# A change to a kernel

A Trainium2 kernel in raw Bass. Each change is traced through the code before it is run; then its result is given, and at the end why.

## The inputs

The reference program's inputs, by name, type and shape:

~~~text
x: float32 [8, 128, 256]
ctx_2048: float32 [8, 128, 256]
L0_xattn_wq: float32 [256, 2048]
L0_xattn_wk: float32 [256, 512]
L0_xattn_wv: float32 [256, 512]
L0_xattn_wo: float32 [2048, 256]
L0_xattn_wk_ctx: float32 [256, 512]
L0_xattn_wv_ctx: float32 [256, 512]
L0_xattn_q_norm_w: float32 [128]
L0_xattn_k_norm_w: float32 [128]
L0_ffn_gate: float32 [8, 256]
L0_ffn_expert_bias: float32 [8]
L0_ffn_w1: float32 [8, 128, 256]
L0_ffn_w2: float32 [8, 256, 128]
L0_ffn_w3: float32 [8, 128, 256]
L0_ffn_shared_w1: float32 [128, 256]
L0_ffn_shared_w2: float32 [256, 128]
L0_ffn_shared_w3: float32 [128, 256]
~~~

## The kernel

This version passes the check below. Parts that the changes do not touch are left out, as marked.

~~~python
from contextlib import ExitStack
import concourse.bass as bass
from concourse import mybir
ALU = mybir.AluOpType
ACT = mybir.ActivationFunctionType
AX_X = mybir.AxisListType.X
F32 = mybir.dt.float32
BF16 = mybir.dt.bfloat16
FP16 = mybir.dt.float16
P = 128
ROPE_THETA = 10000.0
LN_EPS = 1e-5
RMS_EPS = 1e-6
MASKED = -1e30
X_SCALE = 2.0 ** 8
W_SCALE = 2.0 ** 8
# ... lines 17 to 22 left out
XW = X_SCALE * W_SCALE
# ... lines 24 to 32 left out
def xattn_moe_kernel(nc, x, ctx, wq, wk, wv, wo, wk_ctx, wv_ctx, q_norm_w, k_norm_w,
                     gate, expert_bias, w1, w2, w3, sh_w1, sh_w2, sh_w3, cos, sin_signed, out):
    B, L, D = x.shape
    DC = D // P
# ... lines 37 to 39 left out
    E, HID, _ = w1.shape
    TOP_K = 2
    GW = R * P
    NT = 2
    TT = B // NT
    TV = TT // 2
    assert L == P and HID == P and G == 4 and DC == 2 and GW == 512
    with ExitStack() as stack:
        def sb(name, shape, dt=F32):
            return stack.enter_context(nc.sbuf_tensor(name, shape, dt))
        def sem(name):
            return stack.enter_context(nc.semaphore(name))
        x_all = sb("x_all", [P, B, D])
# ... lines 53 to 77 left out
        ident = sb("ident", [P, P])
# ... lines 79 to 87 left out
        scale_w = sb("scale_w", [P, 1])
# ... lines 89 to 110 left out
        wvc_lo = sb("wvc_lo", [P, DC, G * P], FP16)
# ... lines 112 to 126 left out
        qT_hi = sb("qT_hi", [P, GW], FP16)
        qT_lo = sb("qT_lo", [P, GW], FP16)
# ... lines 129 to 133 left out
        kT_hi = sb("kT_hi", [P, G, 2, P], FP16)
        kT_lo = sb("kT_lo", [P, G, 2, P], FP16)
        v_hi = sb("v_hi", [P, 2, G * P], FP16)
        v_lo = sb("v_lo", [P, 2, G * P], FP16)
# ... lines 138 to 142 left out
        pT_hi = sb("pT_hi", [P, 2, GW], FP16)
        pT_lo = sb("pT_lo", [P, 2, GW], FP16)
        oT_hi = sb("oT_hi", [P, G, GW], FP16)
        oT_lo = sb("oT_lo", [P, G, GW], FP16)
        w1_32 = sb("w1_32", [P, E, D])
        w3_32 = w1_32
        w1_b = sb("w1_b", [P, E, D], BF16)
        w3_b = sb("w3_b", [P, E, D], BF16)
        w2_b = sb("w2_b", [P, E, DC, HID], BF16)
# ... lines 152 to 167 stand in the diff
        key = sb("key", [P, B, E])
        ahead = sb("ahead", [P, B, E, E])
# ... lines 170 to 173 left out
        silu_s = spare[:, 0:512]
        hid_s = spare[:, 512:1024]
# ... lines 176 to 178 left out
        xb = [h.bitcast(BF16).rearrange("p (c t d) -> p c t d", c=DC, t=TT) for h in xb_homes]
# ... lines 180 to 182 left out
        hid_e = wk32[:].rearrange("p c n -> p (c n)")[:, 0:512].bitcast(BF16).rearrange("p (a t) -> p a t", a=2)
        proj = [stack.enter_context(nc.psum_tensor(f"proj{i}", [P, 512], F32)) for i in range(2)]
        turn = stack.enter_context(nc.psum_tensor("turn", [P, 512], F32))
        sc_ps = stack.enter_context(nc.psum_tensor("sc_ps", [P, R, 2 * P], F32))
        pt_ps = stack.enter_context(nc.psum_tensor("pt_ps", [P, 2, 512], F32))
        o_ps = stack.enter_context(nc.psum_tensor("o_ps", [P, 512], F32))
# ... lines 189 to 203 left out
        d_sh = sem("d_sh")
        d_out = sem("d_out")
# ... lines 206 to 286 left out
        l2_aggr = sem("l2_aggr")
        l2_var = sem("l2_var")
# ... lines 289 to 298 stand in the diff
        g_step = sem("g_step")
        sh_up = sem("sh_up")
        sh_silu = sem("sh_silu")
        sh_hid = sem("sh_hid")
# ... lines 303 to 312 left out
        y_added = sem("y_added")
        def flat(ap):
            return ap.rearrange("p a b -> p (a b)")
        sc_a, sc_b = flat(sc_ps[:, 0:2, :]), flat(sc_ps[:, 2:4, :])
# ... lines 317 to 319 left out
        shared_banks = (o_ps[:], turn[:])
        gate_ps = (proj[1][:, 0:TT * E], turn[:, 0:TT * E])
        xn2_banks = (proj[1][:], turn[:], sc_a, sc_b)
        half_e = (slice(0, E // 2), slice(E // 2, E))
# ... lines 324 to 326 left out
        def tile_of(k, t):
            n, e = k // E, k % E
            return (xb[k % NB][:, :, t, :], xn2_all[:, n * TT + t, :].rearrange("p (c d) -> p c d", c=DC),
                    weight[:, n * TT + t, e:e + 1])
        block = stack.enter_context(nc.Block())
        quarter_heads = H // 4
        own_wo = slice(2 * quarter_heads, H)
# ... lines 334 to 336 left out
        def _(sp):
            xt = x.rearrange("b l d -> l b d")
            sp.dma_start(x_all[:, 0:1, :], xt[:, 0:1, :]).then_inc(d_x0, 16)
# ... lines 340 to 347 left out
            for g in range(G):
                cols = slice(g * GW, (g + 1) * GW)
                sp.dma_start(wq32[:, :, cols], parts(wq)[:, :, cols]).then_inc(d_wq[g], 16)
                if g == 1:
                    sp.dma_start(wvc[:], parts(wv_ctx)).then_inc(d_wvc, 16)
# ... lines 353 to 360 stand in the diff
            sp.wait_ge(in_turned, 1)
            sp.dma_start(ctx_b[:], ctx[1, :, :]).then_inc(d_ctx, 16)
            sp.wait_ge(w_lo, G + 1)
            sp.dma_start(wo32, parts(wo)).then_inc(d_wo, 16)
            def turn_up(dst, src):
                for half in half_e:
                    sp.dma_start_transpose(dst[:, half].rearrange("p e c n -> p (e c) n"),
                                           src[:, half].rearrange("p e d -> p (e d)")).then_inc(d_wT, 16)
            def turn_down():
                for half in half_e:
                    sp.dma_start_transpose(w2T[:, half].rearrange("p e (c q) -> p (e c) q", c=DC),
                                           w2_b[:, half].rearrange("p e c n -> p (e c n)")).then_inc(d_wT, 16)
            for b in range(B - 1):
# ... lines 374 to 394 left out
                                 w2.rearrange("e (c p) h -> p (e c) h", p=P)).then_inc(d_w2, 16)
                    turn_up(w3T, w3_b)
# ... lines 397 to 412 stand in the diff
            def copy(out_, in_, scale=1.0):
                return nc.scalar.activation(out_, in_, ACT.Copy, scale=scale)
            act.wait_ge(c_zero, 1)
            copy(warm[:], scale_x[:])
            def split_high(src, dst):
                copy(dst, src, W_SCALE).then_inc(w_hi, 1)
            def ln_high(nb):
# ... lines 420 to 422 left out
                elif not isinstance(nb, int) or nb:
                    act.wait_ge(d_xT, 16 * (nb - 1))
                copy(x_hi, xs[:]).then_inc(ln_hi, 1)
            def in_copies(nb):
                act.wait_ge(in_turned, nb + 1)
                copy(xT[:].rearrange("p a c t -> p (a c t)"), turn[:, 0:256].bitcast(FP16)).then_inc(xT_ready, 1)
                copy(flat(cT[:]), turn[:, 256:512], CW).then_inc(cT_ready, 1)
            def ctx_high(nb):
# ... lines 431 to 433 left out
                copy(c16[:, 0], ctx_b[:], C_SCALE).then_inc(c_high, 1)
            def wc_split(i):
                src, dst = ((wkc, wkc_hi), (wvc, wvc_hi[:]))[i]
# ... lines 437 to 439 left out
                copy(dst, src[:], W_SCALE).then_inc(wc_high, 1)
            def squares(bank, dst, junk, made, count, scale, signal):
                act.wait_ge(made, count)
                for h in range(4):
                    head = slice(h * P, (h + 1) * P)
                    last = nc.scalar.activation(junk[:, head], bank[:, head], ACT.Square, scale=scale,
                                                accum_out=dst[:, h:h + 1])
                last.then_inc(signal, 1)
            def kc_squares(nb):
                seen(act, kc_mean, nb)
                squares(turn, kc_ss, kc_junk, kc_proj, nb + 1, float(P) ** -0.5, kc_sq)
            def k_squares(nb):
                seen(act, k_mean, nb)
                squares(proj[1], k_ss, k_junk, k_t12, nb + 1, float(P) ** -0.5, k_sq)
# ... lines 454 to 457 left out
            def q_copy(b, g):
                act.wait_ge(q_turned, G * b + g + 1)
                copy(qT_hi[:], turn[:], Q_SCALE / XW).then_inc(q_high, 1)
            def kc_scale(nb):
                act.wait_ge(kc_root, nb + 1)
                seen(act, kc_turned, nb)
                for g in range(G):
                    cols = slice(g * P, (g + 1) * P)
                    last = copy(kc_n[:, cols], turn[:, cols], kc_r[:, g:g + 1])
                last.then_inc(kc_norm, 1)
            def kc_copy(nb):
                act.wait_ge(kc_turned, nb + 1)
                copy(kT_hi[:, :, 0, :], turn[:].rearrange("p (g t) -> p g t", g=G), kw_scaled[:]).then_inc(kc_high, 1)
            def k_copy(nb):
                act.wait_ge(k_turned, nb + 1)
                copy(kT_hi[:, :, 1, :], proj[0][:].rearrange("p (g t) -> p g t", g=G), K_SCALE).then_inc(k_high, 1)
            def vc_copy(b):
                act.wait_ge(vc_proj, b + 1)
                seen(act, pv_done, G * b)
                copy(v_hi[:, 0, :], proj[1][:], V_SCALE / CW).then_inc(vc_high, 1)
            def v_copy(b):
                act.wait_ge(v_proj, b + 1)
                seen(act, pv_done, G * b)
                copy(v_hi[:, 1, :], turn[:], V_SCALE / XW).then_inc(v_high, 1)
            def exps(b, g, between=()):
# ... lines 483 to 485 left out
                for h in range(R):
# ... lines 487 to 489 left out
                    last = nc.scalar.activation(probs[:, h, :], sc_ps[:, h, :], ACT.Exp, bias=nbias[:, h:h + 1],
                                                scale=q_r[:, g, h:h + 1], accum_out=den[:, h:h + 1])
# ... lines 492 to 494 left out
            def p_copy(u):
                act.wait_ge(p_turned, u + 1)
                for a in range(2):
                    copy(pT_hi[:, a, :], pt_ps[:, a, :], P_SCALE).then_inc(p_high, 1)
            def o_copy(u, g):
                act.wait_ge(pv_done, u + 1)
                copy(oT_hi[:, g, :], o_ps[:], O_SCALE / (P_SCALE * V_SCALE)).then_inc(o_high, 1)
            def wo_split(i):
                act.wait_ge(*((d_wo, 16) if i < 2 else (wo_scaled, 1)))
                heads = slice(i * quarter_heads, (i + 1) * quarter_heads)
# ... lines 505 to 512 stand in the diff
            split_high(wk32[:], wk_hi[:])
            act.wait_ge(d_wq[0], 16)
# ... lines 515 to 520 left out
            copy(kw_scaled[:], kw_col[:], K_SCALE).then_inc(c_kw, 1)
# ... lines 522 to 536 left out
            def row(b, first, last):
                for g in range(G):
                    u = G * b + g
                    if ahead_of(b, g, 1, last):
                        q_copy(*ahead_of(b, g, 1, last))
                    if g == 1 and first:
                        ln_high(b + 1)
                    if g or not first:
                        p_copy(u - 1)
                    exps(b, g, (kc_copy, k_copy) if g == 3 and not last else ())
                    if g == 1 and not first and not last:
                        ln_high(b + 1)
                    if g == 2 and not last:
                        kc_squares(b + 1)
                    if ahead_of(b, g, 2, last):
                        q_squares(*ahead_of(b, g, 2, last))
                    if first and g == 3:
                        wo_split(3)
                    if g == 0:
                        v_copy(b)
                    if (g or not first) and not (g == 3 and last):
                        o_copy(u - 1, (g - 1) % G)
                    if g == 2 and not last:
                        kc_scale(b + 1)
# ... lines 561 to 567 stand in the diff
                        vc_copy(b)
                    if g == 0 and not last:
                        ctx_high(b + 1)
                    if first and g == 1:
                        wo_split(0)
                        wo_split(1)
                    if first and g == 2:
                        wo_split(2)
            row(0, True, False)
# ... lines 577 to 589 stand in the diff
                    token_turned(act, k - NB)
                dst, src, w = tile_of(k, 0)
                copy(dst, src, w).then_inc(e_scaled3, 1)
            def e_act(k):
                act.wait_ge(e_up, k + 1)
                if k >= 2:
                    act.wait_ge(e_hid, k - 1)
# ... lines 597 to 603 stand in the diff
            o_copy(G * B - 1, G - 1)
            for k in range(LEAD - 1):
                e_scale(k)
# ... lines 607 to 613 stand in the diff
            for k in range(E * NT):
                e_act(k)
                if k + LEAD < E * NT:
# ... lines 617 to 622 left out
        def _(pool):
            nc.gpsimd.memset(ident[:], 0.0)
# ... lines 625 to 628 left out
            nc.gpsimd.memset(eps_k[:], RMS_EPS * XW ** 2)
            nc.gpsimd.memset(eps_kc[:], RMS_EPS * CW ** 2)
            nc.gpsimd.memset(eps_ln[:], LN_EPS)
            nc.gpsimd.memset(scale_x[:], X_SCALE)
            nc.gpsimd.memset(scale_w[:], W_SCALE)
            nc.gpsimd.memset(power[:], -0.5).then_inc(c_zero, 1)
            pool.wait_ge(c_zero, 1)
            for m in (ident, ident16, identb):
# ... lines 637 to 650 left out
            def ln_root(nb):
# ... lines 652 to 654 left out
                nc.gpsimd.tensor_tensor(ln_rs[:], ln_r1[:], scale_x[:], ALU.mult).then_inc(ln_rstd, 1)
            def ln_low(nb):
# ... lines 657 to 661 left out
                nc.gpsimd.tensor_tensor(x_lo, xs[:], x_hi, ALU.subtract).then_inc(ln_lo, 1)
# ... lines 663 to 671 left out
            def k_scale(nb):
# ... lines 673 to 675 left out
                nc.gpsimd.tensor_tensor(k_rot[:].rearrange("p (g d) -> p g d", g=G),
                                        k_sum[:].rearrange("p (g d) -> p g d", g=G),
                                        k_r[:].unsqueeze(2).broadcast_to([P, G, P]), ALU.mult).then_inc(k_norm, 1)
# ... lines 679 to 691 left out
            for w, c, s in ((kw_sb, k_cos, k_sin), (qw_sb, q_cos, q_sin)):
                nc.gpsimd.tensor_tensor(c[:], cos_sb[:], w[:], ALU.mult)
                nc.gpsimd.tensor_tensor(s[:, 0:HW], sin_sb[:, 0:HW], w[:, HW:P], ALU.mult)
                nc.gpsimd.tensor_tensor(s[:, HW:P], sin_sb[:, HW:P], w[:, 0:HW], ALU.mult).then_inc(c_tab, 1)
# ... lines 696 to 706 left out
            def row(b, first, last, cast=None):
                for g in range(G):
                    if g == 1 and not last:
                        ln_low(b + 1)
                    if (g in (0, 3) or first) and ahead_of(b, g, 2, last):
                        q_add(*ahead_of(b, g, 2, last))
                    if g == 0 and first:
                        ln_root(b + 1)
                    if g == 2 and not last:
                        kc_roots(b + 1)
                    if ahead_of(b, g, 2, last):
                        if g in (1, 2) and not first:
                            q_add(*ahead_of(b, g, 2, last))
                        if g != 2:
                            q_roots(*ahead_of(b, g, 2, last))
                    if g == 0 and not first and not last:
                        ln_root(b + 1)
                    if g == 1 and not first:
                        l2_root(b - 1)
                    if g == 2 and not last:
                        k_roots(b + 1)
                        k_scale(b + 1)
                        q_roots(b + 1, 0)
                    if first and g == 1:
                        pool.wait_ge(d_wo, 16)
                        nc.gpsimd.tensor_tensor(wo32[:, own_wo, :], wo32[:, own_wo, :],
                                                scale_w[:].unsqueeze(2).broadcast_to([P, H // 2, D]),
                                                ALU.mult).then_inc(wo_scaled, 1)
                    if first and g == 3:
                        pool.wait_ge(wo_high, 4)
                        nc.gpsimd.tensor_tensor(wo_lo[:, own_wo, :], wo32[:, own_wo, :], wo_hi[:, own_wo, :],
                                                ALU.subtract).then_inc(wo_low2, 1)
                    if cast:
                        for i in cast_slots[g]:
                            cast(i)
            row(0, True, False)
            cast_slots = ((0,), (1,), (), (2, 3))
            quarter = E // 4
            w2_32 = w1_32[:].rearrange("p e (c h) -> p e c h", c=DC)
            def cast_to(dst, src, loaded, signal):
                def quarter_cast(i):
                    if i == 0:
                        pool.wait_ge(loaded, 16)
                    e = slice(i * quarter, (i + 1) * quarter)
                    nc.gpsimd.tensor_copy(dst[:, e], src[:, e]).then_inc(signal, 1)
                return quarter_cast
# ... lines 753 to 759 stand in the diff
                n, e = k // E, k % E
                pool.wait_ge(g_weight, n + 1)
                if k >= NB:
                    token_turned(pool, k - NB)
                tiles = slice(n * TT + TV, (n + 1) * TT)
                nc.gpsimd.tensor_tensor(xb[k % NB][:, :, TV:TT, :].rearrange("p c t d -> p t c d"),
                                        xn2_all[:, tiles, :].rearrange("p t (c d) -> p t c d", c=DC),
                                        weight[:, tiles, e:e + 1].unsqueeze(3).broadcast_to([P, TT - TV, DC, P]),
                                        ALU.mult).then_inc(e_scaled2, 1)
# ... lines 769 to 772 left out
            for k in range(3, E * NT):
                e_scale(k)
        @block.vector
        def _(dve):
            def ln_stats(nb):
                dve.wait_ge(d_x0 if isinstance(nb, int) and nb == 0 else d_x, 16)
                nc.vector.bn_stats(ln_st[:], x_all[:, nb, :]).then_inc(ln_stat, 1)
            def ln_gather(nb):
                nc.vector.bn_aggr(ln_mv[:], ln_st[:]).then_inc(ln_aggr, 1)
            def ln_scale(nb):
                dve.wait_ge(ln_rstd, nb + 1)
                seen(dve, ln_lo, nb)
                nc.vector.tensor_scalar(xs[:], x_all[:, nb, :], ln_mv[:, 0:1], ln_rs[:, 0:1],
                                        ALU.subtract, ALU.mult).then_inc(ln_xs, 1)
            def split_low(src, hi, lo, made):
                dve.wait_ge(w_hi, made)
                nc.vector.scalar_tensor_tensor(out=lo, in0=src, scalar=W_SCALE, in1=hi, op0=ALU.mult,
                                               op1=ALU.subtract).then_inc(w_lo, 1)
            def rotate(bank, t1, t2, c, s, signal):
                v = bank[:].rearrange("p (h d) -> p h d", d=P)
                halves = bank[:].rearrange("p (h s d) -> p h s d", s=2, d=P // 2)
                nc.vector.tensor_tensor(t1[:].rearrange("p (h d) -> p h d", d=P), v,
                                        c[:].unsqueeze(1).broadcast_to([P, 4, P]), ALU.mult)
                nc.vector.tensor_tensor(
                    t2[:].rearrange("p (h s d) -> p h s d", s=2, d=P // 2), halves[:, :, ::-1, :],
                    s[:].rearrange("p (s d) -> p s d", s=2).unsqueeze(1).broadcast_to([P, 4, 2, P // 2]),
                    ALU.mult).then_inc(signal, 1)
            def low(lo, src, scale, hi):
                return nc.vector.scalar_tensor_tensor(out=lo, in0=src, scalar=scale, in1=hi, op0=ALU.mult,
                                                      op1=ALU.subtract)
            def ctx_low(nb):
                dve.wait_ge(c_high, nb)
                low(c16[:, 1], ctx_b[:], C_SCALE, c16[:, 0]).then_inc(c_low16, 1)
            def wc_split(i):
                src, hi, lo = ((wkc, wkc_hi, wkc_lo), (wvc, wvc_hi[:], wvc_lo[:]))[i]
                dve.wait_ge(wc_high, i + 1)
                low(lo, src[:], W_SCALE, hi).then_inc(wc_low, 1)
# ... lines 810 to 817 left out
            def q_low(b, g):
                dve.wait_ge(q_high, G * b + g + 1)
                low(qT_lo[:], turn[:], Q_SCALE / XW, qT_hi[:]).then_inc(q_ready, 1)
            def vc_low(b):
                dve.wait_ge(vc_high, b + 1)
                low(v_lo[:, 0, :], proj[1][:], V_SCALE / CW, v_hi[:, 0, :]).then_inc(vc_ready, 1)
            def v_low(b):
                dve.wait_ge(v_high, b + 1)
                low(v_lo[:, 1, :], turn[:], V_SCALE / XW, v_hi[:, 1, :]).then_inc(v_ready, 1)
            def o_low(u, g):
                dve.wait_ge(o_high, u + 1)
                low(oT_lo[:, g, :], o_ps[:], O_SCALE / (P_SCALE * V_SCALE), oT_hi[:, g, :]).then_inc(o_ready, 1)
            def wo_split(i):
                dve.wait_ge(wo_high, i + 1)
                heads = slice(i * quarter_heads, (i + 1) * quarter_heads)
                low(wo_lo[:, heads, :], wo32[:, heads, :], W_SCALE, wo_hi[:, heads, :]).then_inc(wo_low, 1)
# ... lines 834 to 841 left out
            def q_turn(b, g):
# ... lines 843 to 845 left out
                rotate(proj[g % 2], q_t1, q_t2, q_cos, q_sin, q_t12)
            def scores_max(b, g):
# ... lines 848 to 853 left out
                nc.vector.tensor_tensor(nbias[:], nmax[:], q_r[:, g, :], ALU.mult).then_inc(s_bias, 1)
            def normalise(b, g):
# ... lines 856 to 859 left out
                for h in range(R):
                    last = nc.vector.tensor_scalar(probs[:, h, :], probs[:, h, :], rden[:, h:h + 1], None, ALU.mult)
                last.then_inc(s_probs, 1)
            def p_low(u):
                for a in range(2):
                    dve.wait_ge(p_high, 2 * u + 1 + a)
                    low(pT_lo[:, a, :], pt_ps[:, a, :], P_SCALE, pT_hi[:, a, :]).then_inc(p_ready, 1)
            def residual(b):
                dve.wait_ge(wo_done, b + 1)
                nc.vector.scalar_tensor_tensor(out=x_all[:, b, :], in0=proj[0][:, 0:D],
                                               scalar=1.0 / (O_SCALE * W_SCALE), in1=x_all[:, b, :], op0=ALU.mult, op1=ALU.add).then_inc(x1_ready, 1)
                dve.wait_ge(d_x, 16)
                dve.wait_ge(x1_ready, b + 1)
                nc.vector.bn_stats(ln2_st[:], x_all[:, b, :]).then_inc(l2_stat, 1)
# ... lines 874 to 876 left out
            def second_norm(b):
                dve.wait_ge(l2_rstd, b + 1)
                nc.vector.tensor_scalar(xn2_all[:, b, :], x_all[:, b, :], ln2_mv[:, 0:1], ln2_rs[:, 0:1],
# ... lines 880 to 887 stand in the diff
            ln_scale(0)
            split_low(wk32[:], wk_hi[:], wk_lo[:], 1)
# ... lines 890 to 904 left out
            def row(b, first, last):
                for g in range(G):
                    u = G * b + g
# ... lines 908 to 913 stand in the diff
                        split_low(wv32[:], wv_hi[:], wv_lo[:], G + 2)
                    if ahead_of(b, g, 1, last):
                        q_low(*ahead_of(b, g, 1, last))
                    if g == 1 and not first and not last:
                        ln_scale(b + 1)
                    if g or not first:
                        p_low(u - 1)
                    if g == 2 and not first:
# ... lines 922 to 924 left out
                    if g == 0 and not last:
                        ln_stats(b + 1)
# ... lines 927 to 932 stand in the diff
                    normalise(b, g)
                    if g == 3 and first:
# ... lines 935 to 939 left out
                    if g == 1 and not first:
                        residual(b - 1)
                    if g == 1 and first:
# ... lines 943 to 949 stand in the diff
                    if g == 0:
                        vc_low(b)
                    if g == 0 and not last:
                        ctx_low(b + 1)
            row(0, True, False)
            with dve.Fori(1, B - 1) as b:
                row(b, False, False)
            row(B - 1, False, True)
# ... lines 958 to 962 left out
            def router(n, part):
                ts = slice(n * TT, (n + 1) * TT)
                if part == 0:
                    dve.wait_ge(g_exp, n + 1)
                    then_wait(nc.vector.tensor_scalar(r_den[:, ts], r_exp[:, ts], 1.0, None, ALU.add))
                    then_wait(nc.vector.reciprocal(score[:, ts], r_den[:, ts]))
                    then_wait(nc.vector.tensor_tensor(key[:, ts], score[:, ts],
                                                      bias_sb[:].unsqueeze(1).broadcast_to([P, TT, E]), ALU.add))
                if part == 1:
                    rival = key[:, ts].unsqueeze(2).broadcast_to([P, TT, E, E])
                    own = key[:, ts].unsqueeze(3).broadcast_to([P, TT, E, E])
                    nc.vector.tensor_tensor(tied[:, ts], rival, own, ALU.is_equal)
                    then_wait(nc.vector.tensor_tensor(ahead[:, ts], rival, own, ALU.is_gt))
                if part == 2:
                    then_wait(nc.vector.tensor_tensor(tied[:, ts], tied[:, ts],
                                                      lower[:].unsqueeze(1).broadcast_to([P, TT, E, E]), ALU.mult))
                    then_wait(nc.vector.tensor_tensor(ahead[:, ts], ahead[:, ts], tied[:, ts], ALU.add))
                if part == 3:
                    then_wait(nc.vector.tensor_reduce(rank[:, ts], ahead[:, ts], AX_X, ALU.add))
                    nc.vector.scalar_tensor_tensor(out=weight[:, ts], in0=rank[:, ts], scalar=TOP_K - 0.5,
                                                   in1=score[:, ts], op0=ALU.is_lt,
                                                   op1=ALU.mult).then_inc(g_weight, 1)
            def e_scale(k):
# ... lines 986 to 988 left out
                dst, src, w = tile_of(k, 1)
                nc.vector.tensor_scalar(dst, src, w, None, ALU.mult).then_inc(e_scaled, 1)
            def e_hidden(k):
                dve.wait_ge(e_silu, k + 1)
                seen(dve, e_down, k - 1 - (k - 1) // E)
                nc.vector.tensor_tensor(hid_e[:, k % 2, :], up_banks(k)[1], silu_e[:, k % 2, :],
                                        ALU.mult).then_inc(e_hid, 1)
            dve.wait_ge(c_low, 1)
            dve.wait_ge(d_sh, 80)
# ... lines 998 to 1002 left out
            o_low(G * B - 1, G - 1)
            e_scale(0)
# ... lines 1005 to 1016 stand in the diff
                    rows = slice(n * TT + 2 * i, n * TT + 2 * i + 2)
                    nc.vector.tensor_tensor(x_all[:, rows, :], proj[i][:].rearrange("p (t d) -> p t d", d=D),
# ... lines 1019 to 1024 stand in the diff
                    router(1, 0)
# ... lines 1026 to 1029 left out
                if k + LEAD < E * NT:
# ... lines 1031 to 1034 left out
        def _(pe):
            def project(bank, hi, lo, cols, signal):
                n = 0
                for a, w in ((0, hi), (0, lo), (1, hi)):
                    for c in range(DC):
                        last = nc.tensor.matmul(bank[:], xT[:, a, c, :], w[:, c, cols], start=(n == 0),
                                                stop=(n == 3 * DC - 1))
                        n += 1
                last.then_inc(signal, 1)
            def project_ctx(b, bank, w, hi, lo, signal):
# ... lines 1045 to 1048 left out
                for i, (a, w) in enumerate(terms):
                    for c in range(DC):
                        last = nc.tensor.matmul(bank[:], a[:, c, :], w[:, c, :], start=(i == 0 and c == 0),
                                                stop=(i == len(terms) - 1 and c == DC - 1))
                last.then_inc(signal, 1)
            def turn_inputs():
# ... lines 1055 to 1057 left out
                x16 = turn[:, 0:256].bitcast(FP16)
                for a, src in enumerate((x_hi, x_lo)):
                    for c in range(DC):
                        nc.tensor.transpose(x16[:, (a * DC + c) * P:(a * DC + c + 1) * P],
                                            src[:, c * P:(c + 1) * P], ident16[:])
                for c in range(DC):
                    last = nc.tensor.transpose(turn[:, 256 + c * P:256 + (c + 1) * P], ctx_b[:, c * P:(c + 1) * P],
                                               ident[:])
# ... lines 1066 to 1134 left out
            def scores(b, g):
                u = G * b + g
                def product(a, w, h, start):
                    nc.tensor.matmul(sc_ps[:, h, :], a[:, h * P:(h + 1) * P],
                                     w[:, g, :, :].rearrange("p a t -> p (a t)"),
                                     start=start, stop=False, skip_group_check=True)
# ... lines 1141 to 1156 left out
                for h in range(R):
                    product(qT_hi, kT_lo, h, False)
                    last = nc.tensor.matmul(sc_ps[:, h, P:2 * P], identb[:], causal[:], start=False,
                                            stop=(h % 2 == 1), skip_group_check=True)
                last.then_inc(s_done, 1)
            def turn_probs(b, g):
# ... lines 1163 to 1165 left out
                for a in range(2):
                    for h in range(R):
                        last = nc.tensor.transpose(pt_ps[:, a, h * P:(h + 1) * P], probs[:, h, a * P:(a + 1) * P],
                                                   ident[:])
                last.then_inc(p_turned, 1)
            def mix(u, g):
                seen(pe, o_ready, u)
                for a in range(2):
                    pe.wait_ge(p_ready, 2 * u + 1 + a)
                    for i, (v, p) in enumerate(((v_hi, pT_hi), (v_lo, pT_hi), (v_hi, pT_lo))):
# ... lines 1176 to 1178 left out
            def out_quarter(g):
                if g == 0:
                    pe.wait_ge(wo_low2, 1)
                    pe.wait_ge(wo_low, 2)
                    pe.wait_ge(r_sh2, 1)
                pe.wait_ge(o_ready, G * (B - 1) + g + 1)
                for h in range(g * R, (g + 1) * R):
                    for i, (o, w) in enumerate(((oT_hi, wo_hi), (oT_hi, wo_lo), (oT_lo, wo_hi))):
                        last = nc.tensor.matmul(proj[0][:, 0:D], o[:, g, (h % R) * P:(h % R + 1) * P], w[:, h, :],
                                                start=(h == 0 and i == 0), stop=(h == H - 1 and i == 2))
                if g == G - 1:
                    last.then_inc(wo_done, 1)
            def out_proj(b):
# ... lines 1192 to 1195 left out
                for h in range(H):
                    if h == H - R:
                        pe.wait_ge(o_ready, G * b + G)
                    for i, (o, w) in enumerate(((oT_hi, wo_hi), (oT_hi, wo_lo), (oT_lo, wo_hi))):
                        last = nc.tensor.matmul(proj[0][:, 0:D], o[:, h // R, (h % R) * P:(h % R + 1) * P],
                                                w[:, h, :], start=(h == 0 and i == 0), stop=(h == H - 1 and i == 2))
                last.then_inc(wo_done, 1)
            def turn_down_gate():
                pe.wait_ge(d_sh, 80)
                pe.wait_ge(x1_ready, B - 1)
                for c in range(DC):
                    nc.tensor.transpose(proj[0][:, c * P:(c + 1) * P], sh2[:, c, :], ident[:])
                for c in range(DC):
# ... lines 1209 to 1220 stand in the diff
                for c in range(DC):
                    for t in range(2):
                        last = nc.tensor.transpose(xn2_banks[i][:, (2 * c + t) * P:(2 * c + t + 1) * P],
                                                   xn2_all[:, 2 * i + t, c * P:(c + 1) * P], ident[:])
                last.then_inc(n_turned[i], 1)
# ... lines 1226 to 1236 stand in the diff
                    nc.tensor.matmul(o_ps[:, 0:P], identb[:], causal[:], start=True, stop=True)
            pe.wait_ge(c_ready, 1)
# ... lines 1239 to 1256 left out
            def row(b, first, last):
                for g in range(G):
                    u = G * b + g
                    scores(b, g)
                    if ahead_of(b, g, 1, last):
                        q_turn(*ahead_of(b, g, 1, last), last)
                    if g or not first:
                        turn_probs(b, g)
                    if first and g < 2:
                        pe.wait_ge(w_lo, g + 4)
                    if ahead_of(b, g, 2, last):
                        q(*ahead_of(b, g, 2, last))
                    if g == 3 and not last:
                        kc_turn(b + 1)
                        k_turn(b + 1)
                    if g == 2 and not last:
                        kc(b + 1)
                        k(b + 1)
                    if g == 0:
                        vc(b)
                        if not first:
                            mix(u - 1, G - 1)
                        else:
                            pe.wait_ge(w_lo, G + 2)
                        v(b)
                    if g == 1:
                        if not first:
                            out_proj(b - 1)
                        pe.wait_ge(vc_ready, b + 1)
                        pe.wait_ge(v_ready, b + 1)
                    if g == 2 and last:
                        turn_down_gate()
# ... lines 1289 to 1297 stand in the diff
            with pe.Fori(1, B - 1) as b:
                row(b, False, False)
# ... lines 1300 to 1306 stand in the diff
            out_quarter(2)
            out_quarter(3)
            def expert_up(k):
# ... lines 1310 to 1312 left out
                if k < 2:
                    pe.wait_ge(n_ready[2 + k], 1)
                for bank, w in zip(up_banks(k), (w1T, w3T)):
                    for c in range(DC):
                        last = nc.tensor.matmul(bank, w[:, k % E, c, :], xbT[k % NX][:, c, :], start=(c == 0),
                                                stop=(c == DC - 1))
                last.then_inc(e_up, 1)
# ... lines 1320 to 1327 stand in the diff
                if k % E < E - 1:
                    last.then_inc(e_down, 1)
            def shared_up(n):
# ... lines 1331 to 1339 stand in the diff
                    pe.wait_ge(x1_ready, B)
# ... lines 1341 to 1351 stand in the diff
            expert_up(0)
            turn_xn2(3, (s_exp, U))
            shared_down(0)
# ... lines 1355 to 1361 left out
            for k in range(2, E - 1):
                expert_down(k)
# ... lines 1364 to 1371 stand in the diff
_INS = ['x', 'ctx_2048', 'L0_xattn_wq', 'L0_xattn_wk', 'L0_xattn_wv', 'L0_xattn_wo', 'L0_xattn_wk_ctx',
        'L0_xattn_wv_ctx', 'L0_xattn_q_norm_w', 'L0_xattn_k_norm_w', 'L0_ffn_gate', 'L0_ffn_expert_bias',
        'L0_ffn_w1', 'L0_ffn_w2', 'L0_ffn_w3', 'L0_ffn_shared_w1', 'L0_ffn_shared_w2', 'L0_ffn_shared_w3']
def rotary_tables(tokens, width):
# ... lines 1376 to 1378 left out
    freqs = np.outer(np.arange(tokens, dtype=f32), inv).astype(f32)
# ... lines 1380 to 1400 left out
~~~

## The check

Each version is built for the chip and then run in the instruction-level simulator with its race detector on. The run must end, and the outputs must be finite and agree with the reference within bounds. A version can fail by a data race, a semaphore race, a deadlock, NaN or inf, wrong values, a read of memory that it has not written, or a refusal by the build. The simulator fills memory that was never written with NaN and refuses most reads of bytes that still belong to an earlier tile.

## Change 1, to the kernel above

~~~diff
--- before.py
+++ after.py
@@ -152,16 +152,19 @@
         w1T = sb("w1T", [P, E, DC, HID], BF16)
         w3T = sb("w3T", [P, E, DC, HID], BF16)
         w2T = sb("w2T", [P, E, D], BF16)
-        sh1 = sb("sh1", [P, D])
-        sh3 = sb("sh3", [P, D])
+        sh13 = sb("sh13", [P, 2, D])
+        sh13_h = sb("sh13_h", [P, 2, 2, D], FP16)
         sh2 = sb("sh2", [P, DC, HID])
-        sh13T = sb("sh13T", [P, 2, DC, HID])
+        sh13T = sb("sh13T", [P, 2, 2, DC, HID], FP16)
         sh2T = sb("sh2T", [P, D])
         gate_sb = sb("gate_sb", [E, D])
         gateT = sb("gateT", [P, DC, E])
+        gate_hi = sb("gate_hi", [P, DC, E], FP16)
+        gate_lo = sb("gate_lo", [P, DC, E], FP16)
         bias_sb = sb("bias_sb", [P, E])
         lower = sb("lower", [P, E, E])
-        xn2T = sb("xn2T", [P, DC, B * P])
+        xn2T_hi = sb("xn2T_hi", [P, DC, B * P], FP16)
+        xn2T_lo = sb("xn2T_lo", [P, DC, B * P], FP16)
         r_exp = sb("r_exp", [P, B, E])
         r_den = sb("r_den", [P, B, E])
         score = sb("score", [P, B, E])
@@ -289,10 +292,15 @@
         l2_rstd = sem("l2_rstd")
         l2_done = sem("l2_done")
         t_sh2 = sem("t_sh2")
-        t_sh13 = sem("t_sh13")
         r_sh2 = sem("r_sh2")
-        r_sh13 = sem("r_sh13")
+        gate_high = sem("gate_high")
+        gate_ready = sem("gate_ready")
+        sh_scaled = sem("sh_scaled")
+        sh_high = sem("sh_high")
+        sh_low = sem("sh_low")
+        d_shT = sem("d_shT")
         n_turned = [sem(f"n_turned{i}") for i in range(B // 2)]
+        n_high = [sem(f"n_high{i}") for i in range(B // 2)]
         n_ready = [sem(f"n_ready{i}") for i in range(B // 2)]
         g_logit = sem("g_logit")
         g_exp = sem("g_exp")
@@ -353,8 +361,8 @@
                     sp.dma_start(wv32[:], parts(wv)).then_inc(d_wv, 16)
             sp.dma_start(x_all[:, 1:B, :], xt[:, 1:B, :]).then_inc(d_x, 16)
             sp.dma_start(w1_32[:], w1.rearrange("e h d -> h e d")).then_inc(d_w1, 16)
-            sp.dma_start(sh1[:], sh_w1).then_inc(d_sh, 16)
-            sp.dma_start(sh3[:], sh_w3).then_inc(d_sh, 16)
+            sp.dma_start(sh13[:, 0], sh_w1).then_inc(d_sh, 16)
+            sp.dma_start(sh13[:, 1], sh_w3).then_inc(d_sh, 16)
             sp.dma_start(sh2[:], parts(sh_w2)).then_inc(d_sh, 16)
             sp.dma_start(gate_sb[:], gate).then_inc(d_sh, 16)
             sp.dma_start(bias_sb[:], expert_bias.partition_broadcast(P)).then_inc(d_sh, 16)
@@ -397,16 +405,21 @@
                 if b == 3:
                     sp.wait_ge(w2_cast, 4)
                     turn_down()
+                if b == 4:
+                    sp.wait_ge(sh_high, 1)
+                    sp.wait_ge(sh_low, 1)
+                    sp.dma_start_transpose(sh13T[:].rearrange("p s a c h -> p (s a c) h"),
+                                           sh13_h[:].rearrange("p s a d -> p (s a d)")).then_inc(d_shT, 16)
             for k in range(E * NT):
                 for scaled in (e_scaled, e_scaled2, e_scaled3):
                     sp.wait_ge(scaled, k + 1)
                 seen(sp, e_up, k - NX + 1)
                 sp.dma_start_transpose(xbT[k % NX].rearrange("p c (t n) -> p (c t) n", t=TT),
                                        xb[k % NB].rearrange("p c t d -> p (c t d)")).then_inc(d_xbT[k % NX], 16)
-            with sp.Fori(0, B // 2) as i:
+            for i in range(B // 2):
                 sp.wait_ge(y_added, i + 1)
-                sp.dma_start(out.rearrange("b l d -> l b d")[:, bass.ds(i * 2, 2), :],
-                             x_all[:, bass.ds(i * 2, 2), :]).then_inc(d_out, 16)
+                sp.dma_start(out.rearrange("b l d -> l b d")[:, 2 * i:2 * i + 2, :],
+                             x_all[:, 2 * i:2 * i + 2, :]).then_inc(d_out, 16)
             sp.wait_ge(d_out, 16 * (B // 2))
         @block.scalar
         def _(act):
@@ -505,8 +518,8 @@
                 copy(wo_hi[:, heads, :], wo32[:, heads, :], W_SCALE if i < 2 else 1.0).then_inc(wo_high, 1)
             def xn_copy(i):
                 act.wait_ge(n_turned[i], 1)
-                copy(xn2T[:, :, i * 2 * P:(i + 1) * 2 * P],
-                     xn2_banks[i].rearrange("p (c t) -> p c t", c=DC)).then_inc(n_ready[i], 1)
+                copy(xn2T_hi[:, :, i * 2 * P:(i + 1) * 2 * P],
+                     xn2_banks[i].rearrange("p (c t) -> p c t", c=DC), X_SCALE).then_inc(n_high[i], 1)
             ln_high(0)
             in_copies(0)
             act.wait_ge(d_wk, 16)
@@ -561,7 +574,8 @@
                         k_squares(b + 1)
                     if g == 2 and last:
                         act.wait_ge(t_sh2, 1)
-                        copy(gateT[:].rearrange("p c e -> p (c e)"), proj[0][:, D:D + DC * E])
+                        copy(flat(gate_hi[:]), proj[0][:, D:D + DC * E], W_SCALE)
+                        copy(flat(gateT[:]), proj[0][:, D:D + DC * E], W_SCALE).then_inc(gate_high, 1)
                         copy(sh2T[:], proj[0][:, 0:D]).then_inc(r_sh2, 1)
                         xn_copy(1)
                     if g == 0:
@@ -577,13 +591,10 @@
             with act.Fori(1, B - 1) as b:
                 row(b, False, False)
             row(B - 1, False, True)
-            def turned(dst, bank, made, signal, blocks="p e c n -> p (e c n)"):
-                act.wait_ge(made, 1)
-                copy(dst.rearrange(blocks), bank).then_inc(signal, 1)
             def gate_exp(n):
                 act.wait_ge(g_logit, n + 1)
                 nc.scalar.activation(flat(r_exp[:, n * TT:(n + 1) * TT, :]), gate_ps[n], ACT.Exp,
-                                     scale=-1.0).then_inc(g_exp, 1)
+                                     scale=-1.0 / XW).then_inc(g_exp, 1)
             def e_scale(k):
                 act.wait_ge(g_weight, k // E + 1)
                 if k >= NB:
@@ -597,7 +608,6 @@
                 nc.scalar.activation(silu_e[:, k % 2, :], up_banks(k)[0], ACT.Silu).then_inc(e_silu, 1)
             o_copy(G * B - 2, G - 2)
             gate_exp(0)
-            turned(sh13T[:], turn[:], t_sh13, r_sh13, "p a c n -> p (a c n)")
             xn_copy(2)
             p_copy(G * B - 1)
             nc.scalar.activation(warm[:], scale_x[:], ACT.Silu)
@@ -607,7 +617,7 @@
             def shared_silu(n):
                 act.wait_ge(sh_up, n + 1)
                 seen(act, sh_hid, n)
-                nc.scalar.activation(silu_s, shared_banks[0], ACT.Silu).then_inc(sh_silu, 1)
+                nc.scalar.activation(silu_s, shared_banks[0], ACT.Silu, scale=1.0 / XW).then_inc(sh_silu, 1)
             shared_silu(0)
             xn_copy(3)
             e_scale(LEAD - 1)
@@ -753,7 +763,21 @@
             row(1, False, False, cast_to(w1_b, w1_32, d_w1, w1_cast))
             row(2, False, False, cast_to(w3_b, w1_32, d_w3, w3_cast))
             row(3, False, False, cast_to(w2_b, w2_32, d_w2, w2_cast))
-            with pool.Fori(4, B - 1) as b:
+            def shared_split(i):
+                if i == 0:
+                    pool.wait_ge(d_sh, 80)
+                    nc.gpsimd.tensor_tensor(flat(sh13[:]), flat(sh13[:]), scale_w[:].broadcast_to([P, 2 * D]),
+                                            ALU.mult).then_inc(sh_scaled, 1)
+                if i == 1:
+                    pool.wait_ge(sh_scaled, 1)
+                    nc.gpsimd.tensor_copy(sh13_h[:, 0], sh13[:]).then_inc(sh_high, 1)
+                if i == 2:
+                    pool.wait_ge(sh_high, 1)
+                    nc.gpsimd.tensor_tensor(sh13_h[:, 1], sh13[:], sh13_h[:, 0],
+                                            ALU.subtract).then_inc(sh_low, 1)
+            cast_slots = ((0,), (1,), (), (2,))
+            row(4, False, False, shared_split)
+            with pool.Fori(5, B - 1) as b:
                 row(b, False, False)
             row(B - 1, False, True)
             def e_scale(k):
@@ -880,8 +904,18 @@
                                         ALU.subtract, ALU.mult).then_inc(l2_done, 1)
             def xn_copy(i):
                 dve.wait_ge(n_turned[i], 1)
-                nc.vector.tensor_copy(xn2T[:, :, i * 2 * P:(i + 1) * 2 * P],
-                                      xn2_banks[i].rearrange("p (c t) -> p c t", c=DC)).then_inc(n_ready[i], 1)
+                nc.vector.tensor_scalar(xn2T_hi[:, :, i * 2 * P:(i + 1) * 2 * P],
+                                        xn2_banks[i].rearrange("p (c t) -> p c t", c=DC), X_SCALE, None,
+                                        ALU.mult).then_inc(n_high[i], 1)
+            def xn_low(i):
+                dve.wait_ge(n_high[i], 1)
+                tokens = slice(i * 2 * P, (i + 1) * 2 * P)
+                low(xn2T_lo[:, :, tokens], xn2_banks[i].rearrange("p (c t) -> p c t", c=DC), X_SCALE,
+                    xn2T_hi[:, :, tokens]).then_inc(n_ready[i], 1)
+            def gate_split():
+                dve.wait_ge(gate_high, 1)
+                nc.vector.tensor_tensor(flat(gate_lo[:]), flat(gateT[:]), flat(gate_hi[:]),
+                                        ALU.subtract).then_inc(gate_ready, 1)
             ln_stats(0)
             dve.wait_ge(ln_stat, 1)
             ln_gather(0)
@@ -908,6 +942,9 @@
                     if g == 1 and first:
                         ln_scale(b + 1)
                     scores_max(b, g)
+                    if g == 3 and last:
+                        xn_low(1)
+                        o_low(u - 2, 1)
                     if g == 3 and first:
                         wo_split(0)
                     if first and g == 0:
@@ -927,6 +964,7 @@
                         dve.wait_ge(ln_stat, b + 2)
                     if g == 2 and last:
                         xn_copy(0)
+                        xn_low(0)
                     if g == 3 and not last:
                         kc_low(b + 1)
                         k_low(b + 1)
@@ -943,7 +981,9 @@
                         wc_split(1)
                     if g == 0:
                         v_low(b)
-                    if g or not first:
+                    if g == 2 and last:
+                        gate_split()
+                    elif g or not first:
                         o_low(u - 1, (g - 1) % G)
                     if g == 2 and not last:
                         k_add(b + 1)
@@ -1005,12 +1045,14 @@
             e_scale(1)
             residual(B - 1)
             e_scale(2)
+            xn_low(2)
             second_norm(B - 1)
             e_scale(3)
             def shared_hidden(n):
                 dve.wait_ge(sh_silu, n + 1)
                 seen(dve, e_down, n)
-                nc.vector.tensor_tensor(hid_s, shared_banks[1], silu_s, ALU.mult).then_inc(sh_hid, 1)
+                nc.vector.scalar_tensor_tensor(out=hid_s, in0=shared_banks[1], scalar=1.0 / XW, in1=silu_s,
+                                               op0=ALU.mult, op1=ALU.mult).then_inc(sh_hid, 1)
             def add_out(n):
                 for i in range(2):
                     dve.wait_ge(y_down, 2 * n + i + 1)
@@ -1019,6 +1061,7 @@
                                             x_all[:, rows, :], ALU.add).then_inc(y_added, 1)
             shared_hidden(0)
             e_scale(LEAD - 1)
+            xn_low(3)
             for k in range(E * NT):
                 e_hidden(k)
                 if k == 1:
@@ -1209,12 +1252,6 @@
                     last = nc.tensor.transpose(proj[0][:, D + c * E:D + (c + 1) * E], gate_sb[:, c * P:(c + 1) * P],
                                                ident[0:E, 0:E])
                 last.then_inc(t_sh2, 1)
-            def turn_shared():
-                for a, src in enumerate((sh1, sh3)):
-                    for c in range(DC):
-                        last = nc.tensor.transpose(turn[:, (a * DC + c) * P:(a * DC + c + 1) * P],
-                                                   src[:, c * P:(c + 1) * P], ident[:])
-                last.then_inc(t_sh13, 1)
             def turn_xn2(i, free):
                 pe.wait_ge(*free)
                 pe.wait_ge(l2_done, 2 * i + 2)
@@ -1226,11 +1263,13 @@
             def logits(n):
                 for i in (2 * n, 2 * n + 1):
                     pe.wait_ge(n_ready[i], 1)
+                pe.wait_ge(gate_ready, 1)
                 for t in range(TT):
-                    for c in range(DC):
-                        last = nc.tensor.matmul(gate_ps[n][:, t * E:(t + 1) * E],
-                                                xn2T[:, c, (n * TT + t) * P:(n * TT + t + 1) * P],
-                                                gateT[:, c, :], start=(c == 0), stop=(c == DC - 1))
+                    tokens = slice((n * TT + t) * P, (n * TT + t + 1) * P)
+                    for i, (a, w) in enumerate(((xn2T_hi, gate_hi), (xn2T_hi, gate_lo), (xn2T_lo, gate_hi))):
+                        for c in range(DC):
+                            last = nc.tensor.matmul(gate_ps[n][:, t * E:(t + 1) * E], a[:, c, tokens], w[:, c, :],
+                                                    start=(i == 0 and c == 0), stop=(i == 2 and c == DC - 1))
                 last.then_inc(g_logit, 1)
             def keep_warm(count):
                 for _ in range(count):
@@ -1289,9 +1328,8 @@
                         turn_xn2(0, (q_sq, G * B))
                         turn_xn2(1, (q_ready, G * B))
                     if g == 3 and last:
-                        pe.wait_ge(r_sh2, 1)
+                        out_quarter(0)
                         logits(0)
-                        turn_shared()
                     if g:
                         mix(u - 1, g - 1)
             row(0, True, False)
@@ -1300,7 +1338,6 @@
             row(B - 1, False, True)
             U = G * B
             turn_xn2(2, (s_exp, U))
-            out_quarter(0)
             turn_probs(B, 0)
             out_quarter(1)
             mix(U - 1, G - 1)
@@ -1320,8 +1357,11 @@
             def expert_down(k):
                 pe.wait_ge(e_hid, k + 1)
                 for t in range(TT):
+                    if k == E and t % 2 == 0:
+                        pe.wait_ge(y_added, t // 2 + 1)
                     last = nc.tensor.matmul(proj[t // 2][:, (t % 2) * D:(t % 2 + 1) * D],
-                                            hid_e[:, k % 2, t * P:(t + 1) * P], w2T[:, k % E, :], start=False,
+                                            hid_e[:, k % 2, t * P:(t + 1) * P], w2T[:, k % E, :],
+                                            start=(k == E and t % 2 == 0),
                                             stop=(k % E == E - 1 and t % 2 == 1), skip_group_check=True)
                     if k % E == E - 1 and t % 2 == 1:
                         last.then_inc(y_down, 1)
@@ -1331,9 +1371,11 @@
                 for a, bank in enumerate(shared_banks):
                     if n and a:
                         pe.wait_ge(g_exp, 2)
-                    for c in range(DC):
-                        last = nc.tensor.matmul(bank, sh13T[:, a, c, :], xn2T[:, c, n * TT * P:(n + 1) * TT * P],
-                                                start=(c == 0), stop=(c == DC - 1))
+                    tokens = slice(n * TT * P, (n + 1) * TT * P)
+                    for i, (w, x2) in enumerate(((0, xn2T_hi), (1, xn2T_hi), (0, xn2T_lo))):
+                        for c in range(DC):
+                            last = nc.tensor.matmul(bank, sh13T[:, w, a, c, :], x2[:, c, tokens],
+                                                    start=(i == 0 and c == 0), stop=(i == 2 and c == DC - 1))
                 last.then_inc(sh_up, 1)
             def shared_down(n):
                 if n == 0:
@@ -1341,11 +1383,9 @@
                     pe.wait_ge(g_exp, 1)
                 pe.wait_ge(sh_hid, n + 1)
                 for t in range(TT):
-                    if n and t % 2 == 0:
-                        pe.wait_ge(y_added, t // 2 + 1)
                     nc.tensor.matmul(proj[t // 2][:, (t % 2) * D:(t % 2 + 1) * D], hid_s[:, t * P:(t + 1) * P],
-                                     sh2T[:], start=(t % 2 == 0), stop=False, skip_group_check=True)
-            pe.wait_ge(r_sh13, 1)
+                                     sh2T[:], start=(n == 0 and t % 2 == 0), stop=False, skip_group_check=True)
+            pe.wait_ge(d_shT, 16)
             shared_up(0)
             pe.wait_ge(p_ready, 2 * U)
             pe.wait_ge(d_wT, wT_landed)
@@ -1364,8 +1404,9 @@
                 expert_up(k + 2)
             expert_down(E - 1)
             expert_up(E + 1)
-            shared_down(1)
             for k in range(E, E * NT):
+                if k == E * NT - 1:
+                    shared_down(1)
                 expert_down(k)
                 if k + 2 < E * NT:
                     expert_up(k + 2)
~~~

### Trace

1. Inventory, in diff order.
- Buffers: sh1/sh3 become `sh13`; new `sh13_h`, `gate_hi`, `gate_lo`; `sh13T` and xn2T become FP16 high/low pairs.
- Semaphores: t_sh13 and r_sh13 go; gate_high, gate_ready, sh_scaled, sh_high, sh_low, d_shT and `n_high[0..3]` come.
- SP: loads go into `sh13`; a transpose at b == 4; the output loop is unrolled.
- ACT: `xn_copy` writes the high half; gate copies are scaled; `turned` is removed; exp and silu scales are divided by XW.
- Pool: `shared_split` in row 4, Fori from 5.
- DVE: `xn_low`, `gate_split`, `o_low(u - 2, 1)` moved to g 3, `shared_hidden` rescaled.
- PE: `turn_shared` removed, `out_quarter(0)` moved into row B-1, three-term logits and `shared_up`, start flags and y_added waits moved to `expert_down(E)`, `shared_down(1)` moved late.

2. Sizes. Four xn2 banks give B // 2 = 4, so B = 8 and TT = 4. sh13 keeps 2048 bytes; sh13_h adds 2*2*256*2 = 2048; sh13T stays at 2048; the xn2T pair stays at 8192; the gate pair adds DC*E*4 bytes, which is small. Growth is about 2 KiB; the total cannot be formed. Semaphores grow by 10 - 2 = 8, against the Trainium skill's 256 per core; that total is also not printed.

3. Pool split. `shared_split(0)` waits for d_sh 80, which is five DMAs of 16. It multiplies `sh13` in place by `scale_w` broadcast to 512 columns, matching `flat(sh13[:])`. Split 1 waits for sh_scaled and writes `sh13_h[:, 0]`; split 2 waits for sh_high and writes `sh13_h[:, 1]`. All operands are in SBUF. `cast_slots` is reassigned before `row(4, ...)`, giving i = 0 at g 0, 1 at g 1, 2 at g 3. Rows run 4, then Fori 5..6, then 7: none is lost.

4. SP transpose. The source is [128, 1024] FP16, the destination `p (s a c) h` is [128, 8, 128]. Column s,a,c,p lands at partition p, block (s a c), the form `turn_up` already uses. SP waits for both sh_high and sh_low. Can SP blocking here starve row 4? The code before the loop loads ctx[1], and the loop's own loads are left out. The b == 3 branch already waits for a g 3 cast of row 3 through `w2_cast, 4`, so the new wait has the same phase in row 4. The transpose shares SP's stream with the others, so the skill's warning in "DMA: Bandwidth & Descriptors" about two transposing streams is not met. PE waits for `d_shT, 16`, the full count, before `shared_up(0)`.

5. Gate chain at g 2 of the last row. ACT runs exps(b,2), then `o_copy(u - 1, 1)`, then gate_hi, gateT (gate_high) and sh2T (r_sh2). gate_hi carries no increment of its own; the "PSUM" page gives ScalarE's queue as strict FIFO, and engine-attached updates fire on completion, so gateT's increment comes behind the gate_hi write. Both read `proj[0]` after t_sh2. DVE `gate_split` waits for gate_high, and PE waits for gate_ready. Could this cycle? ACT's o_copy needs `mix(u - 1, 1)` on PE, which needs p_ready from `p_low(u - 1)`, issued earlier in DVE's g 2. PE's turn_xn2(1) before that mix needs q_ready 32, from q_low at the head of the same DVE step. `normalise(b, 2)` also precedes `gate_split`. No cycle.

6. Moved o_low. With u = 31 at g 3, `o_low(u - 2, 1)` is u 29, g 1, exactly the one skipped at g 2 (u - 1 with u = 30). o_ready goes 29 after g 1, 30 after this call, 31 after the ordinary call, 32 after the row. PE's `mix(30, 2)` waits for o_ready 30, so o_ps is not overwritten before u 29 is read.

7. `out_quarter(0)` at g 3 waits for o_ready 4*7+1 = 29, available from g 1, and for r_sh2, so ACT has left `proj[0]`. Next `logits(0)` needs n_ready[1], from `xn_low(1)` after `scores_max(b, 3)`. That needs s_done from `scores(b, 3)`, already issued by PE. The preceding p_low(30) needs `turn_probs(b, 3)`, also ahead of out_quarter on PE. Does anything restart the open group in `proj[0]`? logits(0) writes proj[1], mix o_ps, turn_xn2(2) sc_a, turn_probs pt_ps. Nothing does.

8. xn2 banks. High copy, n_high, low read, n_ready: on banks 1 to 3, whose high copy ACT makes, DVE touches the bank only after the high copy is complete, so ACT and DVE never overlap there; on bank 0 DVE makes the high copy itself.

9. Tail order. DVE `residual(B - 1)` needs wo_done from out_quarter(3), which PE issues before expert_up(0); `xn_low(2)` needs n_high[2], ACT after gate_exp(0). Then second_norm(7) lets turn_xn2(3) go, ACT's xn_copy(3) follows shared_silu(0), and `xn_low(3)` follows shared_hidden(0). PE reaches shared_up(0), expert_up(0) and turn_xn2(3) without n_ready[3]. No cycle in the printed lines.

10. Arithmetic. Products carry XW = X_SCALE * W_SCALE; gate_exp uses -1/XW, silu 1/XW, shared_hidden multiplies its bank by 1/XW once. A normalised row of 256 values is at most 16, times 256 is 4096, inside FP16. Three products leave out only low*low. Each logits group of six matmuls starts at i == 0, c == 0 and closes before the next t; a start clears bits, not data, so finished columns stay. The DVE forms take one PSUM input each and write SBUF.

11. Accumulation of half 1. expert_down(E): t = 0 waits for y_added 1 and starts proj[0]; t = 1 has start False on cleared bits and overwrites; t = 2 waits for y_added 2 and starts proj[1]. Later experts accumulate. At k = 2E-1, `shared_down(1)` has start False for n = 1 and accumulates, then expert_down(2E-1) stops and raises y_down. For half 0 `start=(n == 0 and ...)` is kept and k < E never starts. The y_added waits stand behind the same expert_up(E+1) as before, with e_hid E+1 now waited first; DVE's e_hidden(E) needs e_down up to E-1, already issued.

12. hid_s lives longer, until the last expert. It has one printed writer, shared_hidden, with only n = 0 and 1, and n = 1 waits for e_down 1, behind shared_down(0) on PE. Aliases of spare are in left-out lines; cyclic expert buffers would already have met hid_s in the shorter lifetime.

13. Forecast. No fault was found. The riskiest new access is the late read and restart of the y banks, closed by `pe.wait_ge(y_added, t // 2 + 1)` with `start=(k == E and t % 2 == 0)`; next is the delayed o_low, closed by mix's wait on o_ready. Remaining doubt lies in the unseen space total and left-out orderings. The version is expected to pass.

Verdict before the run: it passes the check (chance of passing: 85 in 100).

### Result

The version passed the check. It also gave the right result on a Trainium2 chip.

## Why change 1 passed

A near version failed with a data race:

~~~text
PsumBankConflict: PSUM bank conflict (core 0): DVE READ(proj0) and the earlier Activation READ(proj0) both use PSUM bank 0, partitions 0-31, and nothing orders them: the earlier instruction is Activation instruction #535 and engine DVE is only synchronized with Activation instructions through #534.
Prior Instruction I-617 : ACT Activation out=[dt.float32@sh2T_set:[[256, 128], [1, 256]]] in=[dt.float32@proj0_set:[[512, 128], [1, 256]], 0, 1, 0] func=ActivationFunctionType.Copy  update:S[r_sh2]++1
[cut]
~~~

From that version to this one:

~~~diff
--- before.py
+++ after.py
@@ -159,4 +159,5 @@
         sh2T = sb("sh2T", [P, D])
         gate_sb = sb("gate_sb", [E, D])
+        gateT = sb("gateT", [P, DC, E])
         gate_hi = sb("gate_hi", [P, DC, E], FP16)
         gate_lo = sb("gate_lo", [P, DC, E], FP16)
@@ -574,5 +575,6 @@
                     if g == 2 and last:
                         act.wait_ge(t_sh2, 1)
-                        copy(flat(gate_hi[:]), proj[0][:, D:D + DC * E], W_SCALE).then_inc(gate_high, 1)
+                        copy(flat(gate_hi[:]), proj[0][:, D:D + DC * E], W_SCALE)
+                        copy(flat(gateT[:]), proj[0][:, D:D + DC * E], W_SCALE).then_inc(gate_high, 1)
                         copy(sh2T[:], proj[0][:, 0:D]).then_inc(r_sh2, 1)
                         xn_copy(1)
@@ -913,5 +915,6 @@
             def gate_split():
                 dve.wait_ge(gate_high, 1)
-                low(flat(gate_lo[:]), proj[0][:, D:D + DC * E], W_SCALE, flat(gate_hi[:])).then_inc(gate_ready, 1)
+                nc.vector.tensor_tensor(flat(gate_lo[:]), flat(gateT[:]), flat(gate_hi[:]),
+                                        ALU.subtract).then_inc(gate_ready, 1)
             ln_stats(0)
             dve.wait_ge(ln_stat, 1)
@@ -1222,5 +1225,4 @@
                     pe.wait_ge(wo_low, 2)
                     pe.wait_ge(r_sh2, 1)
-                    pe.wait_ge(gate_ready, 1)
                 pe.wait_ge(o_ready, G * (B - 1) + g + 1)
                 for h in range(g * R, (g + 1) * R):
~~~

The tightest place is `proj[0]` at g == 2 of the last row. It holds the turned gate columns and the columns for `sh2T`, in one bank. ACT reads both, and DVE needs the gate in fp32 to form `gate_lo`.

The near version had DVE read the bank itself: `low(flat(gate_lo[:]), proj[0][:, D:D + DC * E], ...)` behind `gate_high`. That increment sat on the `gate_hi` copy, likely instruction #534. The next ACT instruction on the bank, #535, is `copy(sh2T[:], proj[0][:, 0:D])` with `r_sh2`, and DVE did not wait for it. The message names `DVE READ(proj0)` against that copy. The DVE instruction is cut off, but is likely the one in `gate_split`.

Different columns, and both being reads, do not help. The message and the skill's "PSUM" page both count by bank and quadrant, and the page includes reads against reads.

Here ACT alone reads the gate columns: `copy(flat(gateT[:]), proj[0][:, D:D + DC * E], W_SCALE).then_inc(gate_high, 1)`. `gate_split` subtracts SBUF from SBUF, so the ACT `sh2T` read has no DVE partner. `out_quarter(0)` then needs only `r_sh2`, since both gate copies precede it on ACT's FIFO queue. `logits` still waits for `gate_ready`. The near version on a chip: not run.

The trace in hindsight. Step 5 came nearest: it orders `gate_hi`, `gateT` and `gate_high`, but tests only for a cycle. It never says that `gate_split` reads SBUF alone, which is what keeps DVE off `proj[0]` during the `sh2T` copy. Step 13 ranks the y banks and the delayed o_low as riskiest and omits this place.

Step 7 is false in "The preceding p_low(30)": at g 3 DVE issues `xn_low(1)` and `o_low(u - 2, 1)` before `p_low(u - 1)`. The conclusion stands, because `xn_low(1)` needs even less.

Step 10 is false in "The DVE forms take one PSUM input each": `gate_split` takes none, since `gateT` and `gate_hi` are both in SBUF.

Steps 4, 9 and 12 leaned on left-out lines; step 12's aliasing argument was a guess. The pass settles the space and semaphore totals of step 2 and those orderings for the simulator. The chip result was right too.

To carry over. When a second engine is given a read of a PSUM bank to form a low part, list every access of the first engine to that bank × quadrant, later reads of other columns included. The semaphore waited on must cover every one of them that nothing else orders with the second engine's read, or the second engine should read an SBUF copy.
